# A change to a kernel

A Trainium2 kernel in raw Bass. Each change is traced through the code before it is run; then its result is given, and at the end why.

## The inputs

From the reference program:

~~~python
kernel_name = 'mk_decoder_preln_d4_seqx_r8_e74a7a'
~~~

The reference program's inputs, by name, type and shape:

~~~text
x: float32 [4, 512, 128]
ctx_1024: float32 [4, 32, 128]
mask_BxSxS2_bk0: bool [4, 512, 32]
mask_SxS2_ik1: int32 [512, 32]
L0_attn_ln1_g: float32 [128]
L0_attn_ln1_b: float32 [128]
L0_attn_wq: float32 [128, 128]
L0_attn_wk: float32 [128, 128]
L0_attn_wv: float32 [128, 128]
L0_attn_wo: float32 [128, 128]
L0_attn_ln2_g: float32 [128]
L0_attn_ln2_b: float32 [128]
L0_attn_w1: float32 [128, 512]
L0_attn_w2: float32 [512, 128]
L0_xattn_Wq: float32 [128, 128]
L0_xattn_Wkv: float32 [128, 256]
L0_xattn_Wproj: float32 [128, 128]
L0_xattn_bproj: float32 [128]
L0_ffn_gate_w: float32 [128, 8]
L0_ffn_gate_b: float32 [8]
L0_ffn_w1: float32 [8, 128, 1024]
L0_ffn_b1: float32 [8, 1024]
L0_ffn_w2: float32 [8, 512, 128]
L0_ffn_b2: float32 [8, 128]
L1_attn_rms_weight: float32 [128]
L1_attn_w_A: float32 [128, 128]
L1_attn_b_A: float32 [128]
L1_attn_w_x: float32 [128, 128]
L1_attn_w_sidegate: float32 [128, 128]
L1_attn_w_output: float32 [128, 128]
L1_attn_w_o: float32 [128, 128]
L1_xattn_Wq: float32 [128, 128]
L1_xattn_Wk: float32 [128, 128]
L1_xattn_Wv: float32 [128, 128]
L1_ffn_norm1_w: float32 [128]
L1_ffn_w1: float32 [512, 128]
L1_ffn_act_scale: float32 [1]
L1_ffn_act_bias: float32 [1]
L1_ffn_norm2_w: float32 [512]
L1_ffn_w2: float32 [128, 512]
L2_attn_qkv_w: float32 [3072, 128]
L2_attn_z_w: float32 [1024, 128]
L2_attn_b_w: float32 [8, 128]
L2_attn_a_w: float32 [8, 128]
L2_attn_conv_w: float32 [3072, 1, 4]
L2_attn_dt_bias: float32 [8]
L2_attn_A_log: float32 [8]
L2_attn_norm_w: float32 [128]
L2_attn_out_w: float32 [128, 1024]
L2_xattn_Wq: float32 [128, 128]
L2_xattn_bq: float32 [128]
L2_xattn_Wk: float32 [128, 128]
L2_xattn_bk: float32 [128]
L2_xattn_Wv: float32 [128, 128]
L2_xattn_bv: float32 [128]
L2_xattn_Wo: float32 [128, 128]
L2_xattn_bo: float32 [128]
L2_ffn_gate_w: float32 [64, 128]
L2_ffn_w_gate: float32 [64, 96, 128]
L2_ffn_w_up: float32 [64, 96, 128]
L2_ffn_w_down: float32 [64, 128, 96]
L3_attn_Wq: float32 [128, 128]
L3_attn_bq: float32 [128]
L3_attn_Wk: float32 [128, 128]
L3_attn_bk: float32 [128]
L3_attn_Wv: float32 [128, 128]
L3_attn_bv: float32 [128]
L3_attn_Wo: float32 [128, 128]
L3_attn_bo: float32 [128]
L3_attn_gamma: float32 [128]
L3_attn_beta: float32 [128]
L3_xattn_Wq: float32 [128, 128]
L3_xattn_bq: float32 [128]
L3_xattn_Wk: float32 [128, 128]
L3_xattn_bk: float32 [128]
L3_xattn_Wv: float32 [128, 128]
L3_xattn_bv: float32 [128]
L3_xattn_Wo: float32 [128, 128]
L3_xattn_bo: float32 [128]
L3_ffn_Wm: float32 [1536, 128]
L3_ffn_Wp: float32 [128, 1536]
L3_ffn_Wc1: float32 [32, 128]
L3_ffn_Wc2: float32 [1536, 32]
~~~

## The kernel

This version passes the check below. Parts that the changes do not touch are left out, as marked.

~~~python
import itertools
from contextlib import ExitStack, contextmanager
import numpy as np
import concourse.bass as bass
from concourse import mybir
ALU = mybir.AluOpType
ACT = mybir.ActivationFunctionType
AX = mybir.AxisListType
F32 = mybir.dt.float32
F32R = mybir.dt.float32r
BF16 = mybir.dt.bfloat16
I32 = mybir.dt.int32
B, S, D, M = 4, 512, 128, 32
T = B * S
P = 128
NT, TB = T // P, S // P
H, HD = 16, 8
# ... lines 18 to 40 left out
def after(eng, sem, n):
    if n > 0:
        eng.wait_ge(sem, n)
# ... lines 44 to 50 left out
def sl(i, n=S):
    return slice(i * n, (i + 1) * n)
def norm(nc, k, src, dst, eps, inner=None, scaled=None, onto=None):
# ... lines 54 to 236 left out
                nc.vector.tensor_tensor(y[:, sl(b)], xc[b % 2], rs[b % 2][:, :], ALU.mult).then_inc(s["y_ready"], 1)
# ... lines 238 to 276 left out
def l0_lookup_mlp(nc, k, res, y, x):
    C = 4
    N = B * C
# ... lines 280 to 418 left out
        sq, rs, most, o = ([sb(n, S) for _ in range(2)] for n in ("sq", "rs", "most", "o"))
# ... lines 420 to 423 left out
        put = [sb("put", P, BF16) for _ in terms]
# ... lines 425 to 428 left out
        lifted, v_out, s_out, out = k.ps[0:4], k.ps[5], k.ps[6], k.ps[7]
        next_xc, next_var = (k.ps[4], k.ps[0]), (k.ps[1], k.ps[2])
        rows = lambda c: slice(32 * c, 32 * c + 32)
# ... lines 432 to 618 left out
                nc.vector.tensor_tensor(y[:, sl(b)], xc[b % 2], rs[b % 2][:, :], ALU.mult).then_inc(s["y_ready"], 1)
# ... lines 620 to 701 left out
        src = k.big[:, 0:3 * J * P].rearrange("p (w j e) -> p w j e", w=3, j=J)[:, :, j, :]
        high, low = (t[:, (m % slots) * 3 * P:][:, 0:3 * P].rearrange("p (w e) -> p w e", w=3) for t in (wh, wl))
# ... lines 704 to 712 left out
def layer2(nc, k, x, y, a, mem_after, late):
    G, C, SLOTS, FOUR, W_COLS = 8, 4, 4, 4, 8 * P + 8
# ... lines 715 to 717 left out
    N, NB = firsts[-1], max(len(bs) for bs in blocks)
# ... lines 719 to 727 left out
    rows_in, rows_out = k.sorted_rows, [nc.dram_tensor(f"results_{nc.next_id()}", (n * P, D), F32).ap() for n in limits]
# ... lines 729 to 734 left out
        gt, eq, sel, at = sb("gt", NB * G * G), sb("eq", NB * G * G), sb("sel", 2 * NB * G), sb("at", NB * G)
        oh = [sb("oh", (len(bs) + 1) * G, BF16) for bs in blocks]
        later_bf, ones_bf = sb("later_bf", P, BF16), sb("ones_bf", P, BF16)
        full, need, shift, base = sb("full", G * NB), sb("need", G), sb("shift", G * G), sb("base", G)
# ... lines 739 to 742 left out
        ring = lambda n: k.big[:, N * P + n % SLOTS * W_COLS:][:, 0:W_COLS]
# ... lines 744 to 934 left out
            def lay(q):
                act.wait_ge(s["turned"], q + 1)
                n = min(FOUR, N - FOUR * q) * P
                nc.scalar.activation(xt[:, q % 2 * S:][:, 0:n], k.ps[4][:, 0:n], ACT.Copy).then_inc(s["laid"], 1)
# ... lines 939 to 966 left out
                nc.vector.tensor_reduce(var[:, sl(b, TB)], sq[:, sl(b % 2)].rearrange("p (t d) -> p t d", d=D), AX.X, ALU.add).then_inc(s["summed"], 1)
# ... lines 968 to 983 left out
                nc.vector.tensor_scalar(oh[g][:, 0:n * G], mine(rank, g), 2.0, None, ALU.is_lt).then_inc(s["chosen"], 1)
# ... lines 985 to 1086 left out
        pt, part = [t[0:M, :] for t in fg], mx[:, 0:2]
# ... lines 1088 to 1299 left out
                nc.vector.tensor_tensor(y[:, sl(b)], xc[b % 2], rs[b % 2][:, :], ALU.mult).then_inc(s["y_ready"], 1)
# ... lines 1301 to 1318 left out
                nc.vector.tensor_tensor(x[:, sl(b)], x[:, sl(b)], out_bank, ALU.add).then_inc(s["summed"], 1)
            def normed_again(b):
                dve.wait_ge(s["inv"], 2 * B + b + 1)
                nc.vector.tensor_tensor(y[:, sl(b)], xc_again[b], rs[b % 2][:, :], ALU.mult).then_inc(s["y_ready"], 1)
# ... lines 1323 to 1372 left out
def layer5(nc, k, x, y, a, quant):
    F, C, U, TU = 512, 4, NT // 2, 2
    W = TU * P
    gain, bias = k.w["L1_ffn_act_scale"], k.w["L1_ffn_act_bias"]
# ... lines 1377 to 1391 left out
        half = lambda t, g: t[:, g * NT // 2:(g + 1) * NT // 2]
        tiles = lambda t: t.rearrange("p (t e) -> p t e", e=P)
# ... lines 1394 to 1530 left out
                nc.vector.tensor_reduce(ss1[:, sl(b, TB)], tiles(sq[b % 2][:, :]), AX.X, ALU.add).then_inc(s["summed"], 1)
# ... lines 1532 to 1598 left out
def layer8(nc, k, x, y, a):
    G, F, K8, LAG, R, SLOTS = 64, 96, 8, 2, 2, 3
    J, HALF = G * F // P, NT // 2
    ORDER, DENSE, READY = (2, 3, 0, 1), (2, 3), 2
    N, PAIRS = 2 * J, -(-WIDE_TILES // 2)
    turns = -(-WIDE_TILES // 4)
    tiles = lambda p: range(2 * p, min(2 * p + 2, WIDE_TILES))
# ... lines 1606 to 1610 left out
    rows_in, rows_out = k.wide_rows, nc.dram_tensor(f"results_{nc.next_id()}", (WIDE_TILES * P, D), F32).ap()
    with ExitStack() as mem, stage(nc, names) as (block, s):
# ... lines 1613 to 1625 left out
        rank, at, o = y[:, 2 * S:3 * S], y[:, 3 * S:4 * S], y[:, 2 * S:4 * S]
        rep, xt = k.gone[:, 0:4 * S], k.gone[:, 7 * S:9 * S]
        out = lambda p: (k.gone[:, 9 * S:10 * S], a[:, 3 * S:4 * S])[p // 2 % 2][:, sl(p % 2, 2 * P)]
        rows = [k.gone[:, sl(4 + i)] for i in range(3)] + [y[:, 0:S], y[:, S:2 * S], at]
# ... lines 1630 to 1635 left out
        gate_bank, up_bank, sums = (lambda n: k.ps[2 * (n % 2)]), (lambda n: k.ps[2 * (n % 2) + 1]), (lambda n: k.ps[4 + n % 2])
# ... lines 1637 to 1649 left out
        part = lambda t, m, i: t[:, m % SLOTS * 2 * P + i * P:][:, 0:P]
        @block.sync
        def _(sp):
# ... lines 1653 to 1663 left out
            def store(p):
                n = len(tiles(p))
                sp.wait_ge(s["evicted"], p + 1)
                dst = rows_out[2 * p * P:(2 * p + n) * P, :].rearrange("(n p) d -> p n d", p=P)
# ... lines 1668 to 1688 left out
        def _(pool):
# ... lines 1690 to 1694 left out
            def low(b):
# ... lines 1696 to 1731 left out
        def _(pe):
# ... lines 1733 to 1760 left out
            def place():
# ... lines 1762 to 1764 left out
                for i in range(HALF - 1):
                    later = picked_bf[:, sl(i, G)].unsqueeze(1).broadcast_to([P, HALF - 1 - i, G])
# ... lines 1767 to 1874 left out
        def _(act):
            def high(b):
# ... lines 1877 to 1904 left out
            def lay(q):
                act.wait_ge(s["turned"], q + 1)
                n = min(4, WIDE_TILES - 4 * q) * P
                nc.scalar.activation(xt[:, sl(q % 2)][:, 0:n], turn_bank[:, 0:n], ACT.Copy).then_inc(s["laid"], 1)
            def tile_silu(p):
                n = len(tiles(p))
                act.wait_ge(s["tile_gu"], p + 1)
                src = gu_bank(p)[:, 0:n * 2 * F].rearrange("p (t w f) -> p t w f", t=n, w=2)[:, :, 0, :]
# ... lines 1913 to 1951 left out
        def _(dve):
# ... lines 1953 to 1956 left out
                nc.vector.tensor_tensor(y[:, sl(ORDER[i])], xc[i], rs[i % 2], ALU.mult).then_inc(s["y_ready"], 1)
# ... lines 1958 to 2005 left out
            def put():
                for t in range(HALF):
                    ins = nc.vector.max(spot[:, sl(t, K8)], tmp[:, sl(t, G)])
                link(ins)
                coded = spot[:, :].rearrange("p (i c) -> p i c", c=K8)
                link(nc.vector.tensor_tensor(coded, coded, codes[:, :].unsqueeze(1).broadcast_to([P, HALF, K8]), ALU.subtract))
                nc.vector.tensor_copy(where[:, :], spot[:, :]).then_inc(s["placed"], 1)
# ... lines 2013 to 2016 left out
            def address():
                dve.wait_ge(s["mapped_ps"], 1)
                for i, width in enumerate((F, P)):
                    dst = first_col[0:1, :].rearrange("p (c w t) -> p c w t", w=2, t=4)[:, :, i]
# ... lines 2021 to 2036 left out
            def dense(m):
                scale(2 * m)
                hidden(2 * m)
                if m == 0:
                    locate()
                    situate()
                    code()
                    put()
                scale(2 * m + 1)
                if WIDE_POOLED <= m + 2 < J:
                    split_low(m + 2)
                if 2 * m in WIDE_MIX_AT:
                    mix(WIDE_MIX_AT.index(2 * m))
                hidden(2 * m + 1)
                if 2 * m + 1 in WIDE_MIX_AT:
                    mix(WIDE_MIX_AT.index(2 * m + 1))
            def tile_hidden(p):
# ... lines 2054 to 2056 left out
                src = gu_bank(p)[:, 0:n * 2 * F].rearrange("p (t w f) -> p t w f", t=n, w=2)[:, :, 1, :]
# ... lines 2058 to 2084 left out
            nc.vector.tensor_tensor(tile(sc[0]), tile(sc[0]), wide(mx), ALU.mult).then_inc(s["divided"], 1)
# ... lines 2086 to 2125 left out
def layer6(nc, k, x, y, a):
    HH = 8
# ... lines 2128 to 2139 left out
        bufs["low"] = bufs["y7"] = sb("low", HH * 64)[:, :]
# ... lines 2141 to 2148 left out
def delta_rule(nc, k, x, y, bufs, g, beta, nbeta, gam, ngam, rest, tot, HH):
    GH, C32, PERIOD, TAPS, CHANS, UNITS = 4, 32, 13, 4, 24, NT
    PAIR_W = CHANS * 2 * P
# ... lines 2152 to 2154 left out
    two = lambda phase, *at_: [(slot, phase, n) for n, slot in enumerate(at_)]
# ... lines 2156 to 2166 left out
    with stage(nc, names) as (block, s):
        nn, nt, t, tt, yy, low, y7, state, us, ex, left, z, ss_, rstd_ = (bufs[n] for n in (
            "nn", "nt", "t", "tt", "yy", "low", "y7", "state", "us", "ex", "left", "z", "ss", "rstd"))
        high_logs, low_logs, after_r, g_high, g_low = (bufs[n] for n in ("high_logs", "low_logs", "after", "g_high", "g_low"))
        ea, at, vv, kt, qs = ([bufs[n][u % 2] for u in range(UNITS)] for n in ("ea", "at", "vv", "kt", "qs"))
        heads4 = lambda u: u.rearrange("p (h e) -> p h e", h=GH)
        heads8 = lambda u: u.rearrange("p (h e) -> p h e", h=HH)
        first = lambda u: (u % B * TB + u // B) * HH
        each = lambda m, u, gr: m[:, first(u) + gr * GH:][:, 0:GH].unsqueeze(2).broadcast_to([P, GH, P])
        one = lambda m, u, h: m[:, first(u) + h:][:, 0:1]
        ring = lambda u, m: k.big[:, u // 2 % 2 * PAIR_W + m * 2 * P + u % 2 * P:][:, 0:P]
        q, kk, v = (lambda u, h: ring(u, h)), (lambda u, h: ring(u, HH + h)), (lambda u, h: ring(u, 2 * HH + h))
        st = lambda u, h: state[:, (u % B * HH + h) * P:][:, 0:P]
        bank = lambda j: k.ps[j]
# ... lines 2181 to 2221 left out
        def _(pool):
# ... lines 2223 to 2252 left out
            for slot, u, phase, n in steps():
# ... lines 2254 to 2268 left out
                elif phase == MASK:
                    pool.wait_ge(s["ea"], nth(u, 1))
                    after(pool, s["y"], rise(u - 1, 3))
                    for j in range(4):
                        rows = sl(j, C32)
                        after(pool, s["masked"], 4 * u + j)
                        nc.gpsimd.affine_select(out=heads8(nt)[rows], in_=heads8(ea[u])[rows, :, rows], pattern=[[0, HH], [1, C32]],
                                                compare_op=ALU.is_gt, fill=0.0, base=0, channel_multiplier=-1).then_inc(s["masked"], 1)
# ... lines 2277 to 2596 left out
        def _(dve):
# ... lines 2598 to 2609 left out
                nc.vector.tensor_tensor(y[:, sl(b)], xc[b % 2], rs[b % 2], ALU.mult).then_inc(s["y_ready"], 1)
# ... lines 2611 to 2615 left out
            for m, _ in early:
# ... lines 2617 to 2628 left out
                    link(nc.vector.tensor_copy(after_r, k.w["after"]))
# ... lines 2630 to 2634 left out
                if m == 7:
# ... lines 2636 to 2640 left out
                    nc.vector.tensor_tensor(g_low, g[:, :], g_high.bitcast(F32), ALU.subtract).then_inc(s["g_ready"], 1)
# ... lines 2642 to 2644 left out
            for slot, u, phase, n in steps():
                if phase == START:
                    for i in fresh(slot - 2):
# ... lines 2648 to 2656 left out
                    nc.vector.tensor_tensor(at[u][:, sl(n)], ex[:, sl(n)], bank(1 + n), ALU.mult).then_inc(s["at"], 1)
# ... lines 2658 to 2669 left out
                elif phase == MERGE6:
                    dve.wait_ge(s["z6"], u + 1)
                    dve.wait_ge(s["lows"], 2 * (u + 1))
                    nc.vector.tensor_copy(heads8(low)[32:64, :, 0:32], heads8(bank(3)[32:64, HH * C32:2 * HH * C32])).then_inc(s["z6_dve"], 1)
# ... lines 2674 to 2685 left out
                elif phase == US:
                    dve.wait_ge(s["w"], nth(u, n))
                    after(dve, s["left"], min(nth(u - 1, n), 2 * (UNITS - B)))
# ... lines 2689 to 2698 left out
                elif phase == S_NEW and u // B < TB - 1:
                    dve.wait_ge(s["s_new"], nth(u, n))
                    if u < B:
                        dve.wait_ge(s["z_stored"], 16 * 2 * UNITS)
# ... lines 2703 to 2713 left out
                    dve.wait_ge(s["proj"], u + 1)
                    nc.vector.tensor_tensor(xs, xs, bank(4)[:, 0:P], ALU.add).then_inc(s["added"], 1)
            dve.wait_ge(s["added"], UNITS)
# ... lines 2717 to 2737 stand in the diff
             "turned weights kept summed copied shifted inverted divided proj out "
             "centred squared var ln rooted y_ready sums_ln out_centred out_squared out_var out_ln out_rooted scaled done")
    with ExitStack() as mem, stage(nc, names) as (block, s):
        sb = lambda n, w, dt=F32: mem.enter_context(nc.sbuf_tensor(f"{n}_{nc.next_id()}", [P, w], dt))
        spare_at, past_at, dead_at, gone_at = (k.pack_at + 4 * at for at in k.rooms)
        over = lambda n, at, w: nc.alloc_sbuf_tensor_at(f"{n}_{nc.next_id()}", [P, w], F32R, offset=at)[:, :]
        qr = [over("qr", k.big_at + 4 * 4 * S * b, 4 * S) for b in range(B)]
        kr = [over("kr", k.big_at + 4 * 16 * S, 4 * S), over("kr", k.big_at + 4 * 24 * S, 4 * S), over("kr", k.big_at + 4 * 28 * S, 4 * S),
# ... lines 2746 to 2752 stand in the diff
        part, later4 = sb("part", TB * 3 * H), sb("later4", S, BF16)
        spare, bq, bk = k.w["spare_row"], k.w["L3_attn_bq"], k.w["L3_attn_bk"]
        xc, var = (k.ps[0], k.ps[1], k.ps[4], k.ps[5]), (k.ps[2], k.ps[3], k.ps[2], k.ps[3])
        out_xc, out_var = (k.ps[0], k.ps[1], k.ps[2], k.ps[7]), (k.ps[3], k.ps[4], k.ps[5], k.ps[6])
        sq, rs = ([pt[n][:, sl(d)] for d in range(2)] for n in range(2))
        out_sq, out_rs = ([y[:, sl(2 * n + d)] for d in range(2)] for n in range(2))
        LAST = 2 * B - 1
        both = lambda i: k.all_ps[:, 2 * (i % 3) * S:(2 * (i % 3) + 2) * S]
        @block.gpsimd
        def _(pool):
            def choose(dst, by):
                for j in range(GROUPS):
                    out = dst[:, sl(j, P)].rearrange("p (g e) -> p g e", g=GROUPS)[:, :, (j + by) % 4 * 8:][:, :, 0:8]
                    ins = nc.gpsimd.tensor_copy(out, k.ident.rearrange("p (g e) -> p g e", g=GROUPS)[:, :, 8 * j:8 * j + 8])
                ins.then_inc(s["chosen"], 1)
            for dst in (*q_choice, *k_choice):
                nc.gpsimd.memset(dst.bitcast(F32), 0.0).then_inc(s["cleared"], 1)
            pool.wait_ge(s["cleared"], 4)
            for dst, by in ((q_choice[0], 1), (q_choice[0], 2), (q_choice[1], 3), (k_choice[0], 2), (k_choice[0], 3), (k_choice[1], 1)):
                choose(dst, by)
            for b in range(B):
                nc.gpsimd.memset(mx[b], 0.0).then_inc(s["mx_zeroed"], 1)
            for b in range(1, B):
# ... lines 2776 to 2784 stand in the diff
                nc.gpsimd.memset(vj[n][:, :].rearrange("p (n e) -> p n e", e=64)[:, :, 16:24], 1.0)
                nc.gpsimd.memset(vj[n][:, :].rearrange("p (n e) -> p n e", e=64)[:, :, 56:64], 1.0).then_inc(s["zeroed"], 1)
            def spread(b):
                pool.wait_ge(s["v_out"], b + 1)
                after(pool, s["summed"], UNITS * (b - 1))
                for odd in range(2):
                    dst = vj[b % 2][:, :].rearrange("p (n e) -> p n e", e=64)[:, :, 40 * odd:40 * odd + 8]
                    src = a[:, sl(b)].rearrange("p (n e) -> p n e", e=16)[:, :, 8 * odd:8 * odd + 8]
                    ins = nc.gpsimd.tensor_copy(dst, src)
                ins.then_inc(s["v_spread"], 1)
            pool.wait_ge(s["zeroed"], 4)
# ... lines 2796 to 2805 stand in the diff
        @block.tensor
        def _(pe):
            def centre(b):
# ... lines 2809 to 2813 left out
            def out_centre(b):
                pe.wait_ge(s["out"], b + 1)
                pe.wait_ge(s["weights"], 2 * B * UNITS)
                nc.tensor.matmul(out_xc[b], k.w["centre"], a[:, sl(b)], start=True, stop=True).then_inc(s["out_centred"], 1)
            def out_variance(b):
                pe.wait_ge(s["out_squared"], b + 1)
# ... lines 2820 to 2872 stand in the diff
            def reuse(i):
                if i >= 3:
                    name, n = ring[i - 3]
                    pe.wait_ge(s[name], n + 1)
            def look(at):
                b, n = divmod(at, LOOKS)
                i, kind, key, w, js, gp = looks[n]
                dst = both(place["most", at])
                reuse(place["most", at])
# ... lines 2882 to 2884 left out
                if n == 0:
                    pe.wait_ge(s["q_out"], GROUPS * (b + 1))
                    if b == 0:
                        pe.wait_ge(s["k_first"], GROUPS)
# ... lines 2889 to 2896 stand in the diff
                        mm = nc.tensor.matmul(dst[:, gl * S + c * w:][:, 0:w], qr[b][rows, j * S + i * P:][:, 0:P], kr[b][rows, j * S + key:][:, 0:w],
# ... lines 2898 to 2932 stand in the diff
                pe.wait_ge(s["q_shifted"], GROUPS * min((half + 1) // 2 + 1, B))
                after(pe, s["divided"], half)
                after(pe, s["out"], half // 2)
                nc.tensor.matmul(k.ps[7], k.w["sum_rows"], raw[half % 2], start=True, stop=True).then_inc(s["shifted"], 1)
            def project_out(b):
# ... lines 2938 to 2944 stand in the diff
            variance(1)
            centre(2)
            centre(3)
            dense(0)
# ... lines 2949 to 2970 stand in the diff
                look(at)
# ... lines 2972 to 2994 stand in the diff
            out_centre(1)
            out_centre(2)
            out_variance(0)
# ... lines 2998 to 3002 left out
        @block.scalar
        def _(act):
# ... lines 3005 to 3020 stand in the diff
                nc.scalar.activation(sq[b % 2], xc[b], ACT.Square).then_inc(s["squared"], 1)
            def invert(b):
# ... lines 3023 to 3027 left out
            def invert_sums(half):
                act.wait_ge(s["shifted"], half + 1)
                act.wait_ge(s["proj"], half // 2)
                nc.scalar.activation(o[half % 2], k.ps[7], ACT.Ln).then_inc(s["sums_ln"], 1)
                act.wait_ge(s["sums_ln"], half + 1)
# ... lines 3033 to 3050 left out
            nc.scalar.activation(q_high[0], k.ps[6], ACT.Identity, bias=bq).then_inc(s["first_high"], 1)
            act.wait_ge(s["k_ps"], 1)
# ... lines 3053 to 3071 stand in the diff
                    if p == 0:
                        after(act, s["summed"], u - KEEP + 1)
# ... lines 3074 to 3082 stand in the diff
            out_square(1)
            out_invert(0)
            out_square(2)
# ... lines 3086 to 3090 left out
        def _(dve):
            def add_rows(b):
                dve.wait_ge(s["v_ps"], b + 1)
                nc.vector.tensor_tensor(a[:, sl(b)].rearrange("p (t e) -> p t e", t=TB), k.ps[6].rearrange("p (t e) -> p t e", t=TB),
                                        k.w["L3_attn_bv"].unsqueeze(1).broadcast_to([P, TB, P]), ALU.add).then_inc(s["v_out"], 1)
            def most(at):
                b, n = divmod(at, LOOKS)
                i, kind, key, w, js, gp = looks[n]
                src = both(place["most", at]).rearrange("p (g j w) -> p g j w", g=2, w=w)
                first = (i * 3 + kind) * H + gp * 8
                dst = part[:, first:first + 8].rearrange("p (g j) -> p g j", g=2)[:, :, js[0]:js[0] + len(js)]
                dve.wait_ge(s["scores"], at + 1)
                nc.vector.tensor_reduce(dst, src, AX.X, ALU.max).then_inc(s["most"], 1)
                if n == LOOKS - 1 or looks[n + 1][0] != i:
                    dve.wait_ge(s["most"], at + 1)
                    nc.vector.tensor_reduce(mx[b][:, sl(i, P)].rearrange("p (h e) -> p h e", e=8)[:, :, 0],
                                            part[:, i * 3 * H:(i * 3 + kind + 1) * H].rearrange("p (k h) -> p h k", h=H), AX.X, ALU.max).then_inc(s["m_ready"], 1)
            def shift(b):
                dve.wait_ge(s["m_turned"], b + 1)
                for j in range(GROUPS):
                    nc.vector.scalar_tensor_tensor(out=qr[b][:, sl(j)], in0=k.ps[7], scalar=spare[:, j:j + 1], in1=qr[b][:, sl(j)].bitcast(F32),
                                                   op0=ALU.mult, op1=ALU.subtract).then_inc(s["q_shifted"], 1)
            def first_low(n, low, high, src, bias):
                dve.wait_ge(s["first_high"], n + 1)
                nc.vector.scalar_tensor_tensor(out=low, in0=src, scalar=bias, in1=high.bitcast(F32), op0=ALU.add, op1=ALU.subtract).then_inc(s["first_low"], 1)
            def lay_first_k(j):
                dve.wait_ge(s["k_sp"], j + 1)
                nc.vector.tensor_scalar(kr[0][:, sl(j)], (k.ps[7], k.ps[1])[j % 2], spare[:, j:j + 1], None, ALU.add).then_inc(s["k_first"], 1)
            def divide(half):
                dve.wait_ge(s["inverted"], half + 1)
                nc.vector.tensor_tensor(o[half % 2], raw[half % 2], o[half % 2], ALU.mult).then_inc(s["divided"], 1)
            nc.vector.tensor_scalar(later4[:, :].rearrange("p (t e) -> p t e", t=TB), k.w["key_later"].unsqueeze(1).broadcast_to([P, TB, P]),
                                    -1e30, None, ALU.mult).then_inc(s["masked"], 1)
            def normed(b):
# ... lines 3125 to 3131 stand in the diff
            def add_bias(b):
                dve.wait_ge(s["proj"], b + 1)
                nc.vector.tensor_scalar(a[:, sl(b)], k.ps[7], k.w["L3_attn_bo"], None, ALU.add).then_inc(s["out"], 1)
# ... lines 3135 to 3143 left out
            first_low(0, q_low[0], q_high[0], k.ps[6], bq)
            first_low(1, k_low[0], k_high[0], k.ps[7], bk)
            normed(2)
            for j in range(GROUPS):
                lay_first_k(j)
            normed(3)
            add_rows(0)
# ... lines 3151 to 3158 stand in the diff
            for u in range(B * UNITS):
                b, m = divmod(u, UNITS)
# ... lines 3161 to 3175 stand in the diff
            add_bias(B - 1)
            for b in range(B):
                scale_out(b)
            dve.wait_ge(s["done"], B)
def layer11(nc, k, x, y, a):
    F, R, K, CAND, ROUNDS = 1536, 32, 512, 32, 6
    C, FEW, READY = F // P, K // P, 1
    wm, wp = k.big[:, 0:F], k.big[:, F:2 * F]
    per_step = "up act down out pooled r_ps r scores shifted exps counts reached turned count total decided".split()
    with ExitStack() as mem:
        sb = lambda n, w_, dt=F32, p=P: mem.enter_context(nc.sbuf_tensor(f"{n}_{nc.next_id()}", [p, w_], dt))
        active, new, history, both = (sb(n, C * B) for n in ("active", "new", "history", "both"))
# ... lines 3188 to 3196 left out
        sems = ("centred squared var ln inv y_ready up act pooled_ps pooled r_ps r scores negated exps counts reached down copied added stored "
                "placed same total decided chain")
        with stage(nc, sems) as (block, s):
            sq, rs = ([sb(n, S) for _ in range(2)] for n in ("sq", "rs"))
            hs = [k.big[:, 3 * F + n * S:][:, 0:S] for n in range(B * FEW)]
            sums, ahead = sb("sums", FEW * B), sb("ahead", 1, I32)
            same, hit_bf = sb("same", P, BF16), sb("hit_bf", 1, BF16)
# ... lines 3204 to 3212 left out
            def _(pool):
                nc.gpsimd.tensor_copy(same[:, :], k.w["same_batch"]).then_inc(s["same"], 1)
                for b in range(B):
                    pool.wait_ge(s["copied"], b + 1)
# ... lines 3217 to 3219 left out
            def _(pe):
# ... lines 3221 to 3232 left out
                def down(n):
                    b, c = divmod(n, FEW)
                    if c == 0:
                        after(pe, s["copied"], b - 1)
# ... lines 3237 to 3308 left out
                    nc.vector.tensor_tensor(y[:, sl(b)], xc[b % 2], rs[b % 2][:, :], ALU.mult).then_inc(s["y_ready"], 1)
# ... lines 3310 to 3342 left out
        def map_pe(pe, s, blocks):
            N = B * blocks
# ... lines 3345 to 3434 left out
        with stage(nc, " ".join(f"{n}_{i}" for i in (2, 3) for n in per_step) + " chain marked mask_turned begun ended stored") as (block, s):
            second, third = ({n: s[f"{n}_{i}"] for n in per_step} for i in (2, 3))
# ... lines 3437 to 3481 left out
def program(nc, ap, out, cols, first, last):
    counted.clear()
    with ExitStack() as mem:
# ... lines 3485 to 3488 left out
        k.all_ps = mem.enter_context(nc.psum_tensor("bank", [P, 8 * S], F32))[:, :]
        k.ps = [k.all_ps[:, sl(i)] for i in range(8)]
# ... lines 3491 to 3501 left out
        k.spare = pack[:, cols["L0_attn_wq"][0]:cols["L0_attn_w2"][0] + cols["L0_attn_w2"][1]]
# ... lines 3503 to 3519 left out
        k.ident_bf = sb("ident_bf", P, BF16)[:, :]
# ... lines 3521 to 3578 left out
    row, wo = np.arange(P)[:, None] % 32, f("L3_attn_Wo")
    up = np.concatenate([wo[16:], wo[:16]])
    parts["L3_attn_Wo_low"], parts["L3_attn_Wo_high"] = np.where(row < 16, wo, 0.0), np.where(row < 16, up, 0.0)
    at = np.arange(P)
# ... lines 3583 to 3597 left out
def more_arrays(arrays, f, kblocks):
    at = np.arange(32)
    low = [(at[:, None] >> (n + 1) == at[None] >> (n + 1)) & (at[:, None] >> n & 1 == 1) & (at[None] >> n & 1 == 0) for n in range(5)]
# ... lines 3601 to 3624 left out
    rows = lambda v: np.broadcast_to(v.reshape(1, -1), (P, v.size))
# ... lines 3626 to 3641 left out
    cols, at = {}, 0
# ... lines 3643 to 3659 left out
~~~

## The check

Each version is built for the chip and then run in the instruction-level simulator with its race detector on. The run must end, and the outputs must be finite and agree with the reference within bounds. A version can fail by a data race, a semaphore race, a deadlock, NaN or inf, wrong values, a read of memory that it has not written, or a refusal by the build. The simulator fills memory that was never written with NaN and refuses most reads of bytes that still belong to an earlier tile. The race detector takes semaphore waits and drains, with what follows from them, as order. Queue order serves between TensorE's matmuls and transposes, except in the row-tile case below; on another engine it does not order a compute instruction's write after an earlier compute instruction's read, whatever the distance. It also counts as data races, when nothing orders them, two engines on one PSUM bank and 32-partition quadrant, reads included; two matmuls from different row tiles of one tiling mode into one bank and quadrant; and two Pool instructions in which different Q7 cores both read or both write the same 16 partitions, the cores being counted from each operand's start partition. A wait on an engine's compute instruction covers its earlier compute instructions. Most reads of SBUF or PSUM bytes last written under another tensor's name are refused, padding included.

## Change 1, to the kernel above

~~~diff
--- before.py
+++ after.py
@@ -2717,21 +2717,30 @@
 def layer9(nc, k, x, y, a):
     causal_attention(nc, k, x, y, a)
 def causal_attention(nc, k, x, y, a):
-    GROUPS, UNITS, KEEP, LAG, AHEAD = 4, 16, 4, 3, 4
+    GROUPS, UNITS, HALF, KEEP, LAG, AHEAD = 4, 12, 6, 4, 3, 4
     spans = [[(0, 0, P)], [(0, P, P), (1, 0, P)], [(0, 2 * P, P), (1, 0, 2 * P)], [(0, 3 * P, P), (1, 0, 2 * P), (2, 2 * P, P)]]
     looks = [(i, kind, key, w, js, gp) for i in range(TB) for kind, key, w in spans[i]
              for js in ((range(4),) if w == P else ((0, 1), (2, 3))) for gp in range(2)]
     LOOKS = len(looks)
-    per_unit = [(0, 1, 2, 2) * 3 + (0, 1, 0, 0)] + [(0, 2, 2, 2) + (0, 1, 2, 2) * 2 + (0, 2, 2, 0)] * 2
+    units = [(js, c) for j in (0, 2) for js, c in (((j,), 0), ((j + 1,), 0), ((j,), 1), ((j + 1,), 1), ((j, j + 1), 2), ((j, j + 1), 3))]
+    per_unit = [(1, 1, 2, 2, 1, 2, 1, 1, 2, 2, 1, 0)] + [(2, 2, 2, 2, 1, 2, 2, 2, 2, 2, 1, 0)] * 2
+    LAY_AFTER, LAY_AT, V_AFTER = (5, 8, 11, 14), (2, 4, 7, 9), (3, 7, 10)
     def looks_by(b, m):
         return (b + 1) * LOOKS + (AHEAD if b == 0 else 0) + sum(per_unit[b][:m])
     def looks_in(u):
         b, m = divmod(u, UNITS)
         return range(looks_by(b, m), looks_by(b, m + 1)) if b + 1 < B and m + 1 < UNITS else range(0)
-    ring = [("most", at) for at in range(LOOKS + AHEAD)]
+    ring = []
+    for at in range(LOOKS + AHEAD):
+        ring.append(("most", at))
+        if at in LAY_AFTER:
+            ring.append(("k_out", LAY_AFTER.index(at)))
     for u in range(B * UNITS):
+        b, m = divmod(u, UNITS)
         more = list(looks_in(u))
         ring += [("weights", 2 * u)] + [("most", at) for at in more[:-1]] + [("weights", 2 * u + 1)] + [("most", at) for at in more[-1:]]
+        if b + 2 < B and m in LAY_AT:
+            ring.append(("k_out", GROUPS * (b + 1) + LAY_AT.index(m)))
     place = {item: i for i, item in enumerate(ring)}
     names = ("masked cleared chosen mx_zeroed zeroed q_ps k_ps first_high first_low dense high low q_sp k_sp q_out k_first k_out v_ps v_out v_spread "
              "scores most m_ready m_turned q_shifted "
@@ -2746,7 +2755,9 @@
               over("kr", dead_at, 4 * S)]
         mx = [k.big[:, 20 * S + b * S:][:, 0:S] for b in range(B)]
         q_full, k_full = ([k.big[:, (32 + 2 * n + i) * S:][:, 0:S] for n in range(2)] for i in range(2))
-        q_low, q_high, k_low, k_high = ([over("part", gone_at + 4 * (4 * n + i) * S, S) for n in range(2)] for i in range(4))
+        third = [past_at + 4 * S, dead_at + 16 * S, gone_at + 32 * S, gone_at + 36 * S]
+        q_low, q_high, k_low, k_high = ([over("part", gone_at + 4 * (4 * n + i) * S, S) for n in range(2)] + [over("part", third[i], S)] for i in range(4))
+        slot = (0, 1, 0, 2)
         q_choice, k_choice = ([over("choice", at, S) for at in ats] for ats in ((spare_at, spare_at + 4 * S), (spare_at + 8 * S, past_at)))
         raw, o = ([k.big[:, (32 + n + d) * S:][:, 0:S] for d in range(2)] for n in (0, 2))
         vj, pt = [sb("vj", 4 * S) for _ in range(2)], [sb("pt", 4 * S) for _ in range(KEEP)]
@@ -2776,9 +2787,9 @@
                 for i, (full, high, low) in enumerate(((q_full, q_high, q_low), (k_full, k_high, k_low))):
                     n = 2 * (b - 1) + i + 1
                     pool.wait_ge(s["dense"], n)
-                    nc.gpsimd.tensor_copy(high[b % 2], full[b % 2]).then_inc(s["high"], 1)
+                    nc.gpsimd.tensor_copy(high[slot[b]], full[b % 2]).then_inc(s["high"], 1)
                     pool.wait_ge(s["high"], n)
-                    nc.gpsimd.tensor_tensor(low[b % 2], full[b % 2], high[b % 2].bitcast(F32), ALU.subtract).then_inc(s["low"], 1)
+                    nc.gpsimd.tensor_tensor(low[slot[b]], full[b % 2], high[slot[b]].bitcast(F32), ALU.subtract).then_inc(s["low"], 1)
             for n in range(2):
                 nc.gpsimd.memset(vj[n][:, :], 0.0).then_inc(s["zeroed"], 1)
                 pool.wait_ge(s["zeroed"], 2 * n + 1)
@@ -2796,10 +2807,12 @@
             spread(0)
             spread(1)
             for u in range(B * UNITS):
+                js, c = units[u % UNITS]
                 for p in range(2):
                     pool.wait_ge(s["weights"], 2 * u + p + 1)
-                    diagonal = pt[u % KEEP][:, sl(p, 2 * S)].rearrange("p (g q) -> p g q", g=2)[:, :, 0:P]
-                    nc.gpsimd.affine_select(out=diagonal, in_=diagonal, pattern=[[0, 2], [1, P]], compare_op=ALU.is_ge, fill=0.0,
+                    w = (TB - c) * P
+                    diagonal = pt[u % KEEP][:, sl(p, 2 * S)].rearrange("p (g q) -> p g q", g=2)[:, :, 0:len(js) * w].rearrange("p g (j w) -> p g j w", w=w)[:, :, :, 0:P]
+                    nc.gpsimd.affine_select(out=diagonal, in_=diagonal, pattern=[[0, 2], [0, len(js)], [1, P]], compare_op=ALU.is_ge, fill=0.0,
                                             base=0, channel_multiplier=-1).then_inc(s["kept"], 1)
                 if u % UNITS == 4 and 2 <= u // UNITS + 1 < B:
                     spread(u // UNITS + 1)
@@ -2820,53 +2833,42 @@
                 nc.tensor.matmul(out_var[b], k.mean, out_sq[b % 2], start=True, stop=True).then_inc(s["out_var"], 1)
             def dense(b):
                 pe.wait_ge(s["y_ready"], b + 1)
-                if b == 2:
-                    pe.wait_ge(s["dense"], 1)
-                else:
-                    after(pe, s["v_out"], (0, 1, 0, 2)[b])
+                if b == 1:
+                    pe.wait_ge(s["v_out"], 1)
+                if b > 1:
+                    pe.wait_ge(s["dense"], 2 * b - 3)
                 nc.tensor.matmul(k.ps[6], k.w["L3_attn_Wq"], y[:, sl(b)], start=True, stop=True).then_inc(s["q_ps"], 1)
                 if b == 1:
                     pe.wait_ge(s["k_first"], GROUPS)
-                if b == 2:
-                    pe.wait_ge(s["dense"], 2)
-                if b == 3:
-                    pe.wait_ge(s["k_out"], GROUPS)
+                if b > 1:
+                    pe.wait_ge(s["dense"], 2 * b - 2)
                 nc.tensor.matmul(k.ps[7], k.w["L3_attn_Wk"], y[:, sl(b)], start=True, stop=True).then_inc(s["k_ps"], 1)
-            def lay_q(b, j):
+            def put(out, choice, low, high, j):
+                nc.tensor.matmul(out, choice[1][:, sl(j, P)], low, start=True, stop=False)
+                return nc.tensor.matmul(out, choice[0][:, sl(j, P)], high, start=False, stop=True)
+            def lay_first(j):
+                pe.wait_ge(s["chosen"], 6)
+                pe.wait_ge(s["first_low"], 1)
+                after(pe, s["q_out"], j - 1)
+                if j == 1:
+                    pe.wait_ge(s["y_ready"], 2)
+                put((k.ps[6], k.ps[0])[j % 2], q_choice, q_low[0], q_high[0], j).then_inc(s["q_sp"], 1)
+                pe.wait_ge(s["first_low"], 2)
+                after(pe, s["k_first"], j - 1)
+                put((k.ps[7], k.ps[1])[j % 2], k_choice, k_low[0], k_high[0], j).then_inc(s["k_sp"], 1)
+            def lay(b, j):
+                i = place["k_out", GROUPS * (b - 1) + j]
+                reuse(i)
+                pe.wait_ge(s["low"], 2 * b)
+                put(both(i)[:, 0:S], q_choice, q_low[slot[b]], q_high[slot[b]], j).then_inc(s["q_sp"], 1)
+                put(both(i)[:, S:], k_choice, k_low[slot[b]], k_high[slot[b]], j).then_inc(s["k_sp"], 1)
+            def project_v(b):
                 if b == 0:
-                    pe.wait_ge(s["chosen"], 6)
-                    pe.wait_ge(s["first_low"], 1)
-                    after(pe, s["q_out"], j - 1)
-                    if j == 1:
-                        pe.wait_ge(s["y_ready"], 1)
+                    pe.wait_ge(s["q_out"], GROUPS)
+                elif b == 1:
+                    pe.wait_ge(s["dense"], 5)
                 else:
-                    pe.wait_ge(s["low"], 2 * b - 1)
-                    if j:
-                        pe.wait_ge(s["q_out"], GROUPS * b + j)
-                    elif b < 3:
-                        pe.wait_ge(s["dense"], 2 * b + 1)
-                    else:
-                        pe.wait_ge(s["v_out"], 3)
-                out = first_q[j] if b == 0 else k.ps[6]
-                nc.tensor.matmul(out, q_choice[1][:, sl(j, P)], q_low[b % 2], start=True, stop=False)
-                nc.tensor.matmul(out, q_choice[0][:, sl(j, P)], q_high[b % 2], start=False, stop=True).then_inc(s["q_sp"], 1)
-            def lay_k(b, j):
-                if b == 0:
-                    pe.wait_ge(s["first_low"], 2)
-                    after(pe, s["k_first"], j - 1)
-                    if j == 1:
-                        pe.wait_ge(s["y_ready"], 2)
-                else:
-                    pe.wait_ge(s["low"], 2 * b)
-                    if j or b == 3:
-                        pe.wait_ge(s["k_out"], GROUPS * (b - 1) + j)
-                    else:
-                        pe.wait_ge(s["dense"], 2 * b + 2)
-                out = first_k[j] if b == 0 else k.ps[7]
-                nc.tensor.matmul(out, k_choice[1][:, sl(j, P)], k_low[b % 2], start=True, stop=False)
-                nc.tensor.matmul(out, k_choice[0][:, sl(j, P)], k_high[b % 2], start=False, stop=True).then_inc(s["k_sp"], 1)
-            def project_v(b):
-                pe.wait_ge(s["q_out"], GROUPS * (b + 1))
+                    pe.wait_ge(s["v_out"], b)
                 for t in range(TB):
                     mm = nc.tensor.matmul(k.ps[6][:, sl(t, P)], y[:, sl(b * TB + t, P)], k.w["L3_attn_Wv"], start=True, stop=True)
                 mm.then_inc(s["v_ps"], 1)
@@ -2889,8 +2891,13 @@
                     else:
                         pe.wait_ge(s["k_out"], GROUPS * b)
                 if kind == 0:
-                    for gl in range(2):
-                        nc.tensor.matmul(dst[:, sl(gl)], k.ident_bf, later4[:, :], start=True, stop=False, skip_group_check=True)
+                    for t in range(GROUPS):
+                        for gl in range(2):
+                            r = (t + 2 * gl) % GROUPS
+                            first = 32 * r if t else 0
+                            later = later4[sl(r, 32), :].rearrange("p (t e) -> p t e", t=TB)[:, :, first:]
+                            nc.tensor.matmul(dst[:, sl(gl)].rearrange("p (t e) -> p t e", t=TB)[:, :, first:], k.ident_bf[sl(r, 32), :], later,
+                                             start=t == 0, stop=False, tile_position=(32 * r, 0), skip_group_check=True)
                 for c, j in enumerate(js):
                     for gl in range(2):
                         rows = sl(2 * gp + gl, 32)
@@ -2898,35 +2905,37 @@
                                               start=kind != 0, stop=True, tile_position=(rows.start, 0), skip_group_check=True)
                 mm.then_inc(s["scores"], 1)
             def turn_most(b):
-                pe.wait_ge(s["k_out"], GROUPS * (B - 1))
-                after(pe, s["divided"], 2 * b - 1)
+                pe.wait_ge(s["dense"], 6)
+                after(pe, s["sums_ln"], 2 * b - 1)
                 pe.wait_ge(s["m_ready"], TB * (b + 1))
                 for i in range(TB):
                     mm = nc.tensor.transpose(k.ps[7][:, sl(i, P)], mx[b][:, sl(i, P)], k.ident)
                 mm.then_inc(s["m_turned"], 1)
             def weigh(u, p):
                 b, m = divmod(u, UNITS)
-                j, c = divmod(m, TB)
+                js, c = units[m]
                 i, w = place["weights", 2 * u + p], (TB - c) * P
                 reuse(i)
-                for gl in range(2):
-                    rows = sl(2 * p + gl, 32)
-                    mm = nc.tensor.matmul(both(i)[:, gl * S:][:, 0:w], kr[b][rows, j * S + c * P:][:, 0:P], qr[b][rows, j * S + c * P:][:, 0:w],
-                                          start=True, stop=True, tile_position=(rows.start, 0))
+                for n, j in enumerate(js):
+                    for gl in range(2):
+                        rows = sl(2 * p + gl, 32)
+                        mm = nc.tensor.matmul(both(i)[:, gl * S + n * w:][:, 0:w], kr[b][rows, j * S + c * P:][:, 0:P], qr[b][rows, j * S + c * P:][:, 0:w],
+                                              start=True, stop=True, tile_position=(rows.start, 0))
                 mm.then_inc(s["turned"], 1)
             def values(u):
                 b, m = divmod(u, UNITS)
-                j, c = divmod(m, TB)
+                js, c = units[m]
                 w = (TB - c) * P
                 pe.wait_ge(s["kept"], 2 * (u + 1))
-                if m % 8 == 0:
-                    after(pe, s["copied"], u // 8)
+                if m % HALF == 0:
+                    after(pe, s["copied"], u // HALF)
                 if m == 0:
                     pe.wait_ge(s["v_out"], B)
                     pe.wait_ge(s["v_spread"], b + 1)
-                for g in range(GROUPS):
-                    mm = nc.tensor.matmul(k.ps[6][sl(g, 32), c * P:], vj[b % 2][:, c * S + (4 * g + j) * 32:][:, 0:32], pt[u % KEEP][:, g * S:][:, 0:w],
-                                          start=m % 8 == 0, stop=m % 8 == 7, tile_position=(0, 32 * g))
+                for n, j in enumerate(js):
+                    for g in range(GROUPS):
+                        mm = nc.tensor.matmul(k.ps[6][sl(g, 32), c * P:], vj[b % 2][:, c * S + (4 * g + j) * 32:][:, 0:32], pt[u % KEEP][:, g * S + n * w:][:, 0:w],
+                                              start=m % HALF == 0, stop=m % HALF == HALF - 1 and n == len(js) - 1, tile_position=(0, 32 * g))
                 mm.then_inc(s["summed"], 1)
             def shift_sums(half):
                 pe.wait_ge(s["copied"], half + 1)
@@ -2938,7 +2947,6 @@
                 pe.wait_ge(s["divided"], 2 * (b + 1))
                 nc.tensor.matmul(k.ps[7], k.w["L3_attn_Wo_low"], o[0], start=True, stop=False)
                 nc.tensor.matmul(k.ps[7], k.w["L3_attn_Wo_high"], o[1], start=False, stop=True).then_inc(s["proj"], 1)
-            first_q, first_k = (k.ps[6], k.ps[0]) * 2, (k.ps[7], k.ps[1]) * 2
             centre(0)
             centre(1)
             variance(0)
@@ -2949,22 +2957,18 @@
             variance(2)
             variance(3)
             for j in range(GROUPS):
-                lay_q(0, j)
-                lay_k(0, j)
+                lay_first(j)
             project_v(0)
             dense(1)
             pe.wait_ge(s["masked"], 1)
             for at in range(LOOKS):
                 look(at)
-                if at == 1:
-                    dense(2)
-                if at in (8, 13, 18):
-                    project_v((at - 3) // 5)
-                elif at >= 4 and at < 18:
-                    lay_q((at + 1) // 5, (at + 1) % 5)
-                    lay_k((at + 1) // 5, (at + 1) % 5)
-                if at == 8:
-                    dense(3)
+                if at < 2:
+                    dense(at + 2)
+                if at in V_AFTER:
+                    project_v(V_AFTER.index(at) + 1)
+                if at in LAY_AFTER:
+                    lay(1, LAY_AFTER.index(at))
             look(LOOKS)
             turn_most(0)
             for at in range(LOOKS + 1, LOOKS + AHEAD):
@@ -2972,23 +2976,24 @@
             for u in range(B * UNITS + LAG):
                 b, m = divmod(u, UNITS)
                 if u < B * UNITS:
-                    if m % TB == 0:
-                        pe.wait_ge(s["q_shifted"], u // TB + 1)
+                    pe.wait_ge(s["q_shifted"], GROUPS * b + max(units[m][0]) + 1)
                     weigh(u, 0)
                     for at in looks_in(u)[:-1]:
                         look(at)
                     weigh(u, 1)
                     for at in looks_in(u)[-1:]:
                         look(at)
+                    if b + 2 < B and m in LAY_AT:
+                        lay(b + 2, LAY_AT.index(m))
                 if 0 <= u - LAG < B * UNITS:
                     values(u - LAG)
-                if b and m == 4:
+                if b and m == 3:
                     shift_sums(2 * b - 1)
-                if b and m == 9:
+                if b and m == 6:
                     project_out(b - 1)
-                if b < B and m == 12:
+                if b < B and m == 9:
                     shift_sums(2 * b)
-                if b + 1 < B and m == 15:
+                if b + 1 < B and m == 11:
                     turn_most(b + 1)
             out_centre(0)
             shift_sums(LAST)
@@ -3005,16 +3010,20 @@
             nc.scalar.preload_act_table_set(LN_EXP)
             def dense(b):
                 act.wait_ge(s["q_ps"], b + 1)
+                if b == 3:
+                    act.wait_ge(s["low"], 2)
                 nc.scalar.activation(q_full[b % 2], k.ps[6], ACT.Identity, bias=bq).then_inc(s["dense"], 1)
                 act.wait_ge(s["k_ps"], b + 1)
                 nc.scalar.activation(k_full[b % 2], k.ps[7], ACT.Identity, bias=bk).then_inc(s["dense"], 1)
-            def lay_q(b, j):
+            def lay_first_q(j):
+                act.wait_ge(s["q_sp"], j + 1)
+                nc.scalar.activation(qr[0][:, sl(j)], (k.ps[6], k.ps[0])[j % 2], ACT.Identity).then_inc(s["q_out"], 1)
+            def lay(b, j):
+                src = both(place["k_out", GROUPS * (b - 1) + j])
                 act.wait_ge(s["q_sp"], GROUPS * b + j + 1)
-                src = (k.ps[6], k.ps[0])[j % 2] if b == 0 else k.ps[6]
-                nc.scalar.activation(qr[b][:, sl(j)], src, ACT.Identity).then_inc(s["q_out"], 1)
-            def lay_k(b, j):
+                nc.scalar.activation(qr[b][:, sl(j)], src[:, 0:S], ACT.Identity).then_inc(s["q_out"], 1)
                 act.wait_ge(s["k_sp"], GROUPS * b + j + 1)
-                nc.scalar.activation(kr[b][:, sl(j)], k.ps[7], ACT.Identity, bias=spare[:, j:j + 1]).then_inc(s["k_out"], 1)
+                nc.scalar.activation(kr[b][:, sl(j)], src[:, S:], ACT.Identity, bias=spare[:, j:j + 1]).then_inc(s["k_out"], 1)
             def square(b):
                 act.wait_ge(s["centred"], b + 1)
                 after(act, s["var"], b - 1)
@@ -3053,19 +3062,16 @@
             nc.scalar.activation(k_high[0], k.ps[7], ACT.Identity, bias=bk).then_inc(s["first_high"], 1)
             invert(2)
             for j in range(GROUPS):
-                lay_q(0, j)
+                lay_first_q(j)
             invert(3)
-            dense(1)
-            dense(2)
             for b in range(1, B):
-                for j in range(GROUPS):
-                    lay_q(b, j)
-                    lay_k(b, j)
-                if b == 1:
-                    dense(3)
+                dense(b)
+            for j in range(GROUPS):
+                lay(1, j)
             for u in range(B * UNITS):
                 b, m = divmod(u, UNITS)
-                w = (TB - u % TB) * P
+                js, c = units[m]
+                w = len(js) * (TB - c) * P
                 for p in range(2):
                     n = 2 * u + p
                     act.wait_ge(s["turned"], n + 1)
@@ -3074,9 +3080,11 @@
                     src = both(place["weights", n]).rearrange("p (g q) -> p g q", g=2)[:, :, 0:w]
                     dst = pt[u % KEEP][:, sl(p, 2 * S)].rearrange("p (g q) -> p g q", g=2)[:, :, 0:w]
                     nc.scalar.activation(dst, src, ACT.Exp, scale=-HD ** -0.5).then_inc(s["weights"], 1)
-                if b and m == 5:
+                if b + 2 < B and m in LAY_AT:
+                    lay(b + 2, LAY_AT.index(m))
+                if b and m == 4:
                     invert_sums(2 * b - 1)
-                if m == 13:
+                if m == 10:
                     invert_sums(2 * b)
             out_square(0)
             invert_sums(LAST)
@@ -3125,7 +3133,7 @@
                 dve.wait_ge(s["rooted"], b + 1)
                 nc.vector.tensor_tensor(y[:, sl(b)], xc[b], rs[b % 2], ALU.mult).then_inc(s["y_ready"], 1)
             def copy_sums(half):
-                dve.wait_ge(s["summed"], 8 * (half + 1))
+                dve.wait_ge(s["summed"], HALF * (half + 1))
                 after(dve, s["shifted"], half - 1)
                 after(dve, s["divided"], half - 1)
                 nc.vector.tensor_copy(raw[half % 2], k.ps[6]).then_inc(s["copied"], 1)
@@ -3151,8 +3159,8 @@
             dve.wait_ge(s["mx_zeroed"], B)
             for at in range(LOOKS + 1):
                 most(at)
-                if at in (8, 13, 18):
-                    add_rows((at - 3) // 5)
+                if at in V_AFTER:
+                    add_rows(V_AFTER.index(at) + 1)
             shift(0)
             for at in range(LOOKS + 1, LOOKS + AHEAD):
                 most(at)
@@ -3161,15 +3169,15 @@
                 v = u - LAG
                 for at in looks_in(u):
                     most(at)
-                if v >= 0 and v % 8 == 7 and v < B * UNITS:
-                    copy_sums(v // 8)
-                if b and m == 6:
+                if v >= 0 and v % HALF == HALF - 1 and v < B * UNITS:
+                    copy_sums(v // HALF)
+                if b and m == 5:
                     divide(2 * b - 1)
-                if b and m == 10:
+                if b and m == 7:
                     add_bias(b - 1)
-                if m == 14:
+                if m == 11:
                     divide(2 * b)
-                if b + 1 < B and m == 15:
+                if b + 1 < B and m == 11:
                     shift(b + 1)
             copy_sums(LAST)
             divide(LAST)
~~~

### Trace

1. Hunks in order.
- Constants: UNITS 16→12, HALF=6, `units` merges j pairs for c=2,3, new `per_unit`, LAY_AFTER, LAY_AT, V_AFTER; the ring gains `k_out` items.
- Buffers: a third set of q/k low/high at `third`, `slot=(0,1,0,2)`.
- Pool: the split writes `slot[b]`; `affine_select` gains a j dimension.
- PE: new `dense` waits, `put`, `lay_first`, `lay` into `both(i)`, new `project_v` waits.
- `look`: the mask matmuls become four 32-row tiles per bank.
- `turn_most` waits; `weigh` and `values` loop over js; PE schedule moved.
- ACT: `dense(3)` waits `low`; `lay` reads ring banks; Exp width `len(js)*(TB-c)*P`.
- DVE: HALF counts, V_AFTER, moved `divide`, `add_bias`, `shift`.

2. Counts. Looks per i are 2, 4, 6, 8, so LOOKS=20. `sum(per_unit[0][:11])` is 16, plus AHEAD 4, giving 20. For b=1,2 the first 11 entries sum to 20. Every look is issued once.

3. Ring order against PE issue. The ring starts most0..5, k_out0, most6..8, k_out1, and PE runs `look(at)` then `lay(1, ..)` in the same order. In the unit loop both put `k_out` after the last look. `reuse` for a `k_out` item waits `k_out >= n+1`. ACT counts 1..4 for b=1 and 5..8 for b=2, matching n = 4(b-1)+j. The q copy precedes the k copy on ACT, so that wait frees both banks.

4. Mask tiles: do two row tiles write one bank without order? For gl=0, r = t: (t=0, r=0, first 0), (1, 1, 32), (2, 2, 64), (3, 3, 96). For gl=1, r = (t+2)%4: (0, 2, first 0), (1, 3, 96), (2, 0, 0), (3, 1, 32). All four gl=0 matmuls write `dst[:, sl(0)]`, one bank, with `tile_position=(32 * r, 0)`. The stationary operand `k.ident_bf[sl(r, 32), :]` has 128 columns, so each writes all 128 partitions, all four quadrants. At look 0, place 0, `both(0)` covers banks 0 and 1. Bank 0 receives row tile 0 at t=0 and row tile 32 at t=1, columns overlapping from 32 on.

5. What orders them? No `then_inc` hangs on a mask matmul and no `pe.wait_ge` stands in the t loop. Between the two bank-0 writes lies only the bank-1 matmul of row tile 64. The Trainium skill, "PSUM — Partial Sum Buffer", states that different row tiles may not access one bank at once, that software must synchronise them, and that such writes raise the collision error. The check drops queue order across row tiles and counts this pair as a race. `skip_group_check=True` is named for the accumulation group and contains no wait. The old mask matmul carried no `tile_position`, a different tiling mode from the 32-row score matmul, so the old code held no such pair. The score matmul of look 0 (gp=0, gl=0, row tile 0) also follows mask t=3 (row tile 96) into bank 0 unordered. Finding: a row-tile bank conflict at look 0, on every schedule.

6. Mask values and legality. Row tile r gives keys 32r..32r+31 of partitions; the skipped columns below `first` would add zero if `key_later` is zero there, and that array's definition is left out. t=0 has `start=True` with first=0 and writes the whole bank. Both operands start at partition 32r, equal to the tile row, and are bf16. The output is a strided fp32 pattern inside one bank. No printed rule refuses it.

7. Does anything fail before look 0? `lay_first(1)` waits `y_ready >= 2`, which frees ps0 and ps1 after `normed(0)` and `normed(1)`. `lay_first(0)` writes ps6 after `first_low >= 1`, itself after `first_high`, and ps7 after `first_low >= 2`. `project_v(0)` waits `q_out >= 4`, `dense(1)` waits `v_out >= 1` and `k_first >= 4`. Look 0 waits `q_out >= 4` and `k_first >= 4`, freeing banks 0 and 1. These close.

8. Third buffers. `past_at + 4*S` lies directly after `k_choice[1]` (2048 bytes). `dead_at + 16*S` follows `kr[3]` (8192 bytes). `gone_at + 32*S` and `+36*S` follow the eight parts ending at byte 32*S. The sizes of `k.rooms` are left out, so the bounds cannot be formed. Pool writes slot 2 under its own name before `lay(3)` reads it behind `low >= 6`.

9. Slot 0 for b=2. Pool waits `dense >= 3`, ACT's `dense(2)` waits `q_ps >= 3`, a PE matmul later than `lay_first`'s reads, which covers them. `q_full[1]` at b=3 waits `low >= 2`, covering Pool's reads of both b=1 full tiles.

10. Bank 6 in the prologue. `dense(2)` waits `dense >= 1`, `dense(3)` waits `dense >= 3`, `project_v(1)` waits `dense >= 5`, later ones wait `v_out >= b`. ps7 waits 2, 4, then `turn_most(0)` waits 6. Each write follows the last reader.

11. Deadlock in the prologue? `lay(1,0)` at look 5 needs `low >= 2`, from `dense >= 2`, available. ACT `dense(3)` needs the same. `add_rows(1)` after `most(3)` needs `project_v(1)`, issued after look 3. No cycle.

12. Removed wait `k_out >= 12` in `turn_most`. Look 20 waits `q_out >= 8` and `k_out >= 4`, both from `lay(1,3)` at look 14. Batch 2's first look comes at u=12, after `lay(2,3)` at u=9. `shift(b)` follows `m_turned`, which follows those looks.

13. ps7 in the main loop, batch b≥1: `shift_sums(2b-1)` at m=3, Ln at m=4, `divide` at m=5, `project_out` at m=6 behind `divided >= 2b`, `add_bias` at m=7, `shift_sums(2b)` at m=9 behind `out >= b`, Ln at m=10. `turn_most(b+1)` waits `sums_ln >= 2b+1`, the Ln of half 2b, the last printed reader of ps7. The rest of `invert_sums` is left out.

14. `values`. With m%6==0, js has one entry, c=0, so the start covers the whole bank per column tile. For m=4, w=256 and n*w reaches 256; for m=5, w=128. Exp width is 512 and 256, within S. In `weigh`, each bank gets only one row tile. `copy_sums(0)` at u=8 waits `summed >= 6`, and `values(6)` at u=9 waits `copied >= 1`.

15. Pool `spread(2)` at u=16 waits `summed >= 12`; `values(11)` runs at u=14 and needs only `kept >= 24`. The new `affine_select` has three pattern entries for three free dimensions, on the same partitions in and out.

16. Weighing. Counts, ring reuse and bank hand-overs close. The room bounds of step 8 stay unseen. The fault of steps 4 and 5 arises at the first look, on every schedule: several row tiles of one tiling mode write bank 0 and bank 1 with no semaphore between them. The expected first failure is a data race reported as a PSUM bank conflict.

Verdict before the run: it fails with a data race (chance of passing: 14 in 100).

### Result

The version failed with a data race.

~~~text
PsumBankConflict: PSUM bank conflict (core 0): PE WRITE(bank) and the earlier PE WRITE(bank) both use PSUM bank 0, partitions 0-31, and nothing orders them: the earlier instruction is PE instruction #9656 and engine PE is only synchronized with PE instructions through #9653. PSUM collision: two Tensor Engine matmuls from different row tiles (stationary operands at SBUF partitions 0 and 32, tiling mode 32x128) write the same PSUM bank quadrant (partitions 0-127 and 0-127) without ordering. The PE array runs different row tiles of one tiling mode concurrently; on trn2 this is NRT error 1004 (PSUM_COLLISION) at 4 or more fp32 columns per matmul and silently wrong sums at 1-2 columns.
Prior Instruction I-29239 :  PE Matmult wait:S[k_first_28807]>=4 out=[dt.float32@bank_set:[[4096, 128], [1, 512]]] in=[dt.bfloat16@later4_28897_set:[[512, 32], [1, 512]], dt.bfloat16@ident_bf_set:[[128, 32], [1, 128]]] start_tensor_calc=True stop_tensor_calc=False tile_size=(32, 128) tile_position=(0, 0) 
Current Instruction I-29241 :  PE Matmult out=[dt.float32@bank_set+32:[[4096, 128], [128, 4], [1, 96]]] in=[dt.bfloat16@later4_28897_set+16416:[[512, 32], [128, 4], [1, 96]], dt.bfloat16@ident_bf_set+4096:[[128, 32], [1, 128]]] start_tensor_calc=False stop_tensor_calc=False tile_size=(32, 128) tile_position=(32, 0) 
~~~

## Trying a fix

Steps 4 and 5 found this fault. Prior I-29239 is the mask of look 0 at t=0, gl=0, `tile_position=(0, 0)`; current I-29241 is t=1, gl=0, position (32, 0), both in bank 0. PE is synchronized only through #9653, before #9656. A full-array mask removes the row-tile pair.

~~~diff
--- before.py
+++ after.py
@@ -2892,11 +2892,6 @@
                         pe.wait_ge(s["k_out"], GROUPS * b)
                 if kind == 0:
-                    for t in range(GROUPS):
-                        for gl in range(2):
-                            r = (t + 2 * gl) % GROUPS
-                            first = 32 * r if t else 0
-                            later = later4[sl(r, 32), :].rearrange("p (t e) -> p t e", t=TB)[:, :, first:]
-                            nc.tensor.matmul(dst[:, sl(gl)].rearrange("p (t e) -> p t e", t=TB)[:, :, first:], k.ident_bf[sl(r, 32), :], later,
-                                             start=t == 0, stop=False, tile_position=(32 * r, 0), skip_group_check=True)
+                    for gl in range(2):
+                        nc.tensor.matmul(dst[:, sl(gl)], k.ident_bf, later4[:, :], start=True, stop=False, skip_group_check=True)
                 for c, j in enumerate(js):
                     for gl in range(2):
~~~

One 128-row mask matmul per bank, as in the passing kernel, leaves no two row tiles of one mode in a bank within one look: the score matmuls of a look use one row tile per bank, as do those of one `weigh` call. Unit merging, the ring with `k_out` items and the third buffers stay. Their counts close in the code. The main risk is the unseen room sizes behind `third`, or a left-out reader of ps7, which this first fault would have hidden. Chance of passing: 80 in 100.

The patched version passed the check.

The run confirms that the pair in `look` was the only fault that the check reported, and that the rest of the change passes with it gone; on a chip it was not run. The patch cures the fault, since the writes themselves are gone. It gives up the 32-row mask tiles with their trimmed columns. The forecast's worry over `third` and ps7 rested on left-out lines.

## Why change 1 failed

The Trainium skill, "PSUM — Partial Sum Buffer", gives the rule: different row tiles of one tiling mode may not write one bank and quadrant at once, and software must order them. Before the change the mask was one full-array matmul per bank, and the score matmuls after it kept one row tile per bank.

A chip would be harmed: by the same page, such overlapping writes of 4 or more fp32 columns raise error 1004.

The trace in hindsight. Steps 4 and 5 decided it.

Step 6 is false in "keys 32r..32r+31 of partitions": `qr` is the stationary operand in `look`, so the output's partitions are queries and its columns are keys.

Step 5's second pair, mask t=3 (row tile 96) against the score matmul (row tile 0), was not reported, since the run stopped earlier; the patched version lacks it.

Steps 6, 8 and 13 rested on left-out lines. The patched version keeps `third` and the `sums_ln` wait, which settles steps 8 and 13 for the simulator. The skipped mask columns of step 6 were never run to the end.

To carry over. When a matmul is split into row tiles with `tile_position`, list for each PSUM bank and quadrant which row tiles write it, the following tiled matmuls included. Two different row tiles of one tiling mode in one bank and quadrant need a semaphore wait or a drain between them, or separate banks or quadrants, or a full-array matmul in place of the row tiles, as in the patch.
